# A change to a kernel

A Trainium2 kernel in raw Bass. Each change is traced through the code before it is run; then its result is given, and at the end why.

## The inputs

From the reference program:

~~~python
kernel_name = 'mk_adaln_d2_jaxref_r8_933be4'
~~~

The reference program's inputs, by name, type and shape:

~~~text
L0_attn_x: float32 [4, 1024, 128]
L0_attn_Wq: float32 [128, 128]
L0_attn_bq: float32 [128]
L0_attn_Wk: float32 [128, 128]
L0_attn_bk: float32 [128]
L0_attn_Wv: float32 [128, 128]
L0_attn_bv: float32 [128]
L0_attn_Wo: float32 [128, 128]
L0_attn_bo: float32 [128]
L0_ffn_gate_w: float32 [16, 128]
L0_ffn_gate_bias: float32 [16]
L0_ffn_w1: float32 [16, 64, 128]
L0_ffn_w2: float32 [16, 128, 64]
L0_ffn_w3: float32 [16, 64, 128]
L0_ffn_ws1: float32 [64, 128]
L0_ffn_ws2: float32 [128, 64]
L0_ffn_ws3: float32 [64, 128]
L0_c: float32 [4, 128]
L0_wmod: float32 [128, 768]
L1_attn_w_qkv: float32 [384, 128]
L1_attn_w_out: float32 [128, 128]
L1_ffn_wqkv: float32 [2, 128, 1536]
L1_ffn_q_scale: float32 [2, 64]
L1_ffn_k_scale: float32 [2, 64]
L1_ffn_wo: float32 [2, 512, 128]
L1_ffn_ln_g: float32 [2, 128]
L1_ffn_ln_b: float32 [2, 128]
L1_ffn_w1: float32 [2, 128, 682]
L1_ffn_b1: float32 [2, 682]
L1_ffn_w2: float32 [2, 341, 128]
L1_ffn_b2: float32 [2, 128]
L1_c: float32 [4, 128]
L1_wmod: float32 [128, 768]
~~~

## The kernel

This version passes the check below. Parts that the changes do not touch are left out, as marked.

~~~python
from contextlib import ExitStack
import numpy as np
import concourse.bass as bass
from concourse import mybir
F32 = mybir.dt.float32
BF16 = mybir.dt.bfloat16
F32R = mybir.dt.float32r
ALU = mybir.AluOpType
ACT = mybir.ActivationFunctionType
AX = mybir.AxisListType
P = 128
B, S, D = 4, 1024, 128
TB = S // P
NT = B * TB
# ... lines 15 to 21 left out
E, INTER, TOPK, NG, TOPG = 16, 64, 4, 4, 2
# ... lines 23 to 27 left out
DEPTH, H2, DH2, W2 = 2, 8, 64, 64
INNER = H2 * DH2
KEYS2 = 2 * W2
HID = int(D * 4 * 2 / 3)
HC = -(-HID // P)
class Signal:
    def __init__(self, sem, base=0):
        self.sem, self.base = sem, base
    def at(self, n):
        return self.base + n
# ... lines 38 to 56 left out
class Core:
# ... lines 58 to 62 left out
        self.ident = sb("ident", [P, P])
# ... lines 64 to 70 left out
        self.PS = ctx.enter_context(nc.psum_tensor("PS", [P, 8, 512], F32))
# ... lines 72 to 75 left out
        self.resid_done = signal("resid_done")
# ... lines 77 to 87 left out
    def bank(self, st, k, n=1):
# ... lines 89 to 114 left out
    def ln_transpose(self, pe, u, n, resid=None):
        for st in STREAMS:
            if resid is not None:
                pe.wait_ge(self.resid_done.sem, self.resid_done.at(resid + st))
# ... lines 119 to 132 left out
def setup(c, A):
    nc, X, PS, bank, ident, identb, signal = c.nc, c.X, c.PS, c.bank, c.ident, c.identb, c.counter
# ... lines 135 to 203 left out
def linear_attention(c, A, ex):
    nc, X, PS, bank, ident, identb, signal = c.nc, c.X, c.PS, c.bank, c.ident, c.identb, c.counter
    with ExitStack() as sc:
# ... lines 207 to 234 left out
        with nc.Block() as block:
# ... lines 236 to 311 left out
            def _(act):
                with act.Fori(0, 2) as bi:
# ... lines 314 to 330 left out
                    for st in STREAMS:
                        act.wait_ge(ctxT_psum.sem, ctxT_psum.at(2 * bi + st + 1))
                        act.activation(cxT[:, st, :], bank(st, 0)[:, 0:D], ACT.Copy).then_inc(ctxT_ready.sem, 1)
            @block.tensor
            def _(pe):
                pe.wait_ge(w_loaded.sem, 16 * 5)
                pe.wait_ge(consts.sem, 1)
                with pe.Fori(0, 2) as bi:
# ... lines 339 to 361 left out
                    for st in STREAMS:
                        pe.wait_ge(ctx_scaled.sem, ctx_scaled.at(2 * bi + st + 1))
                        pe.wait_ge(qT_ready.sem, qT_ready.at(4 * bi + 2 + st + 1))
                        pe.transpose(bank(st, 0)[:, 0:D], cx[:, st, :], ident[:, :]).then_inc(ctxT_psum.sem, 1)
# ... lines 366 to 384 left out
class Experts:
# ... lines 386 to 401 left out
    def split(self, pool):
        pool.wait_ge(self.loaded.sem, 16 * 5)
        for k, (w, hi, lo) in enumerate(((self.w1, self.w1_hi, self.w1_lo), (self.w3, self.w3_hi, self.w3_lo))):
            pool.tensor_copy(hi[:, :], w[:, :]).then_inc(self.w_split.sem, 1)
            pool.wait_ge(self.w_split.sem, self.w_split.at(2 * k + 1))
            pool.tensor_tensor(lo[:, :], w[:, :], hi[:, :], ALU.subtract).then_inc(self.w_split.sem, 1)
# ... lines 408 to 419 left out
def moe(c, A, ex):
    nc, X, PS, bank, ident, signal = c.nc, c.X, c.PS, c.bank, c.ident, c.counter
# ... lines 422 to 427 left out
    with ExitStack() as sc:
        def ssb(name, shape, dt=F32):
            return sc.enter_context(nc.sbuf_tensor(name, shape, dt))
        h_hi, h_lo = ssb("h_hi", [P, NT * P], F32R), ssb("h_lo", [P, NT * P], F32R)
# ... lines 432 to 452 left out
        def tile(r, st, i):
            return X[:, TB * r + G4 * st + i, :]
# ... lines 455 to 461 left out
        with nc.Block() as block:
# ... lines 463 to 480 left out
            def _(pool):
# ... lines 482 to 487 left out
                def split_h(r, st):
                    pool.wait_ge(hi_ready.sem, hi_ready.at(2 * r + st + 1))
                    pool.tensor_tensor(h_lo[:, tok(2 * r + st)], c.hT[:, st, :], h_hi[:, tok(2 * r + st)],
                                       ALU.subtract).then_inc(h_split.sem, 1)
                def weigh(s):
                    g, k = divmod(s, NU)
                    if k in (1, 1 + NJ // 2):
                        ready = comb_loaded[g % 2][k // (1 + NJ // 2)]
                        pool.wait_ge(ready.sem, ready.at(32 * (g // 2 + 1)))
                    if k:
                        pool.wait_ge(gated.sem, gated.at(s + 1))
                        pool.tensor_tensor(uu[:, s % 4, :], uu[:, s % 4, :], cb[:, g % 2, ORDER[k], :], ALU.mult)\
                            .then_inc(u_ready.sem, 1)
# ... lines 501 to 517 left out
            def _(pe):
# ... lines 519 to 536 left out
                def turn_comb(r):
# ... lines 538 to 540 left out
                    pe.transpose(PS[:, LB, 2 * P:3 * P], comb[:, :, :].rearrange("p e t -> p (e t)"),
                                 ident[:, :]).then_inc(combT_psum.sem, 1)
                def up(s):
                    g, j = s // NU, ORDER[s % NU]
                    if s % NU == 0:
                        pe.wait_ge(h_split.sem, h_split.at(g + 1))
                    if s >= 2:
                        pe.wait_ge(gated.sem, gated.at(s - 1))
                    cols = slice(j * P, (j + 1) * P)
                    for k, (hi, lo) in enumerate(((ex.w1_hi, ex.w1_lo), (ex.w3_hi, ex.w3_lo))):
                        out = PS[:, 2 * (s % 2) + k, :]
                        pe.matmul(out, hi[:, cols], h_hi[:, tok(g)], start=True, stop=False)
                        pe.matmul(out, hi[:, cols], h_lo[:, tok(g)], start=False, stop=False)
                        last = pe.matmul(out, lo[:, cols], h_hi[:, tok(g)], start=False, stop=True)
                    last.then_inc(up_ready.sem, 1)
# ... lines 556 to 591 left out
            def _(act):
                def whole(r, st):
                    n = 2 * r + st
                    act.wait_ge(c.xnT_ready.sem, c.xnT_ready.at(n + 1))
                    if r:
                        act.wait_ge(logit_ready.sem, logit_ready.at(r))
                        act.wait_ge(h_split.sem, h_split.at(n - 1))
                    act.activation(c.hT[:, st, :], PS[:, xbank(r, st), :], ACT.Identity, scale=c.modT[:, 0, 4, r:r + 1],
                                   bias=c.modT[:, 0, 3, r:r + 1]).then_inc(c.hT_ready.sem, 1)
# ... lines 601 to 609 left out
                def take_comb(r):
# ... lines 611 to 613 left out
                    act.activation(combT[:, :], PS[:, LB, 2 * P:3 * P], ACT.Copy).then_inc(combT_ready.sem, 1)
# ... lines 615 to 646 left out
            def _(dve):
# ... lines 648 to 663 left out
                def scores(r):
                    dve.wait_ge(tanh_ready.sem, tanh_ready.at(r + 1))
                    dve.tensor_scalar(score[:, :, :], th[:, :, :], 0.5, 0.5, ALU.mult, ALU.add).then_inc(scored.sem, 1)
                    dve.wait_ge(scored.sem, scored.at(r + 1))
                    steps(dve.tensor_tensor(biased[:, :, :], score[:, :, :], bc(ex.gbias[:, :], 1, TB), ALU.add))
                    steps(dve.tensor_reduce(gmax[:, :, :], biased[:, :, :].rearrange("p t (g e) -> p t g e", e=EG),
                                            AX.X, ALU.max))
# ... lines 671 to 751 left out
def windowed_attention(c, A, Z):
    nc, X, PS, ident, identb = c.nc, c.X, c.PS, c.ident, c.identb
    STEPS = 4
    U = B * TB
    with ExitStack() as sc:
# ... lines 757 to 779 left out
        TBANK, UBANK, FBANK = 4, 5, 7
# ... lines 781 to 788 left out
        u_psum, o_ready, oT_psum, oT_ready, y_ready = (signal("u_psum"), signal("o_ready"), signal("oT_psum"), signal("oT_ready"),
# ... lines 790 to 858 left out
        def tile(u):
            return u // B, u % B
        def xt(u):
            return X[:, TB * (u % B) + u // B, :]
        with nc.Block() as block:
            @block.gpsimd
            def _(pool):
# ... lines 866 to 881 left out
                def stream(w):
# ... lines 883 to 887 left out
                    chain(pool.tensor_scalar(zn[:, par, :], xt(w), zmeanvar[:, par, 0:1], zrstd[:, par, :],
                                             ALU.subtract, ALU.mult))
# ... lines 890 to 906 left out
            def _(dve):
# ... lines 908 to 912 left out
                def apply(v):
                    st = v % 2
                    dve.wait_ge(c.rstd_ready.sem, c.rstd_ready.at(v + 1))
                    dve.tensor_scalar(c.xn[:, st, 0, :], xt(v), c.meanvar[:, st, 0, 0:1], c.rstd[:, st, 0:1],
                                      ALU.subtract, ALU.mult).then_inc(c.xn_ready.sem, 1)
                def divide(w):
                    o = PS[:, UBANK + w % 2, 0:H1 * VW1].rearrange("p (h e) -> p h e", e=VW1)
                    dve.wait_ge(u_psum.sem, w + 1)
                    chain(dve.reciprocal(rz[:, :], o[:, :, DH1]))
                    dve.tensor_tensor(on[:, w % 2, :, :], o[:, :, 0:DH1], bc(rz[:, :], 2, DH1), ALU.mult).then_inc(o_ready.sem, 1)
                def resid(w):
# ... lines 924 to 933 left out
                def softmax(k):
# ... lines 935 to 942 left out
                    dve.tensor_tensor(out, s[:, :, :, 0:2 * W1], bc(mx[:, par, :, :], 3, 2 * W1), ALU.subtract)
                    dve.tensor_tensor(outp, s[:, :, :, 2 * W1:KEYS1], bc(mx[:, par, :, :], 3, PRE),
                                      ALU.subtract).then_inc(p_shifted.sem, 1)
# ... lines 946 to 950 left out
                for u in range(U):
                    for s in range(STEPS):
# ... lines 953 to 958 left out
                        elif s == 1 and u >= 2:
                            resid(u - 2)
                        elif s == 2 and u >= 1:
                            divide(u - 1)
                        elif s == 3 and u >= 2:
                            zstats(u - 2)
                resid(U - 2)
                zstats(U - 2)
                divide(U - 1)
                resid(U - 1)
# ... lines 969 to 971 left out
            def _(act):
# ... lines 973 to 977 left out
                def front_qkv(v):
# ... lines 979 to 982 left out
                    act.activation(q[:, b, :], PS[:, FBANK, 0:P], ACT.Copy, scale=float(DH1) ** -0.5)
                    if v >= 2:
                        act.wait_ge(kx_ready.sem, v - 1)
                    act.activation(kraw[:, v % 2, :], PS[:, FBANK, P:2 * P], ACT.Copy)
# ... lines 987 to 989 left out
                    act.activation(vv[0:W1, b, :, 1 - t % 2, 0:DH1], own[0:W1, :, :], ACT.Copy)
                    act.activation(vv[:, b, :, t % 2, 0:DH1], own, ACT.Copy).then_inc(qkv_evac.sem, 1)
                def take_o(w):
                    act.wait_ge(oT_psum.sem, w + 1)
                    act.activation(oT[:, w % 2, :], PS[:, UBANK + w % 2, OT0:OT0 + P], ACT.Copy).then_inc(oT_ready.sem, 1)
                def take_p(k):
                    act.wait_ge(pT_psum.sem, k + 1)
                    act.activation(pa[:, k % 2, :, :].rearrange("p j q -> p (j q)"), PS[:, TBANK, :], ACT.Copy).then_inc(pT_ready.sem, 1)
                def take_pre(g):
                    act.wait_ge(preT_psum.sem, g + 1)
                    act.activation(pb[:, g % 2, :], PS[:, FBANK, PRE0:PRE0 + P], ACT.Copy).then_inc(preT_ready.sem, 1)
# ... lines 1001 to 1012 left out
                for u in range(U):
                    for s in range(STEPS):
# ... lines 1015 to 1017 left out
                        elif s == 3 and u + 2 < U:
                            front_qkv(u + 2)
                        if k >= 1:
                            take_p(k - 1)
# ... lines 1022 to 1026 left out
                take_p(STEPS * U - 1)
# ... lines 1028 to 1030 left out
            def _(pe):
                def front_t(v):
# ... lines 1033 to 1035 left out
                    elif v >= 3:
                        pe.wait_ge(preT_ready.sem, 2 * (v - 2))
                    elif v == 2:
                        pe.wait_ge(qkv_evac.sem, v)
                    pe.transpose(PS[:, FBANK, 0:P], c.xn[:, v % 2, 0, :], ident[:, :]).then_inc(c.xnT_ready.sem, 1)
# ... lines 1041 to 1048 left out
                def scores(k):
                    u, s = k // STEPS, k % STEPS
                    t, b = tile(u)
                    g, e = s // 2, s % 2
                    if s == 0:
                        pe.wait_ge(kx_ready.sem, u + 1)
                    if k >= 2:
                        pe.wait_ge(p_shifted.sem, k - 1)
                    out = PS[:, 2 * (k % 2):2 * (k % 2) + 2, 0:2 * KEYS1].rearrange("p i (j k) -> p i j k", k=KEYS1)
                    for i in range(2):
                        pe.matmul(out[:, i, :, :], identb[:, :], bc(mask[:, min(t, 1), :], 1, 2), start=True, stop=True)
                    for rel in (True, False):
                        for blk in range(2):
                            rows = slice(blk * W1, (blk + 1) * W1)
                            slot = (t + 1 + blk) % 2
                            for i in range(2):
                                r = 32 * (2 * g + i)
                                kk = kx[r:r + 32, b, 2 * e:2 * e + 2, :]
                                if rel:
                                    kk = kk[:, :, 0:3 * W1].rearrange("p h (s k) -> p h s k", k=W1)[:, :, 0:2 + slot:1 + slot, :]
                                    o = out[rows, i, :, 0:2 * W1].rearrange("p j (s k) -> p j s k", s=2)
                                else:
                                    kk, o = kk[:, :, 3 * W1:3 * W1 + PRE], out[rows, i, :, 2 * W1:KEYS1]
                                last = pe.matmul(o, q[r:r + 32, b, rows], kk, start=False, stop=True, skip_group_check=True)
                    last.then_inc(s_ready.sem, 1)
                def transpose_p(k):
# ... lines 1075 to 1078 left out
                    for j in range(4):
                        last = pe.transpose(PS[:, TBANK, j * P:(j + 1) * P], pm[:, g % 2, 4 * (j // 2) + 2 * e + j % 2, :],
                                            ident[:, :])
                    last.then_inc(pT_psum.sem, 1)
                def transpose_pre(g):
                    u = g // 2
                    if g % 2 == 0:
                        if u + 2 < U:
                            pe.wait_ge(c.hT_ready.sem, c.hT_ready.at(u + 3))
                        elif g >= 1:
                            pe.wait_ge(preT_ready.sem, g)
                    elif u + 2 < U:
# ... lines 1091 to 1093 left out
                    pe.transpose(PS[:, FBANK, PRE0:PRE0 + P], pp[:, g % 2, :, :].rearrange("p h k -> p (h k)"), ident[:, :]).then_inc(preT_psum.sem, 1)
                def weigh(k):
                    u, s = k // STEPS, k % STEPS
                    t, b = tile(u)
                    g, e = s // 2, s % 2
                    ub = UBANK + u % 2
                    pe.wait_ge(pT_ready.sem, k + 1)
                    if s == 0 and u >= 2:
                        pe.wait_ge(c.resid_done.sem, c.resid_done.at(u - 1))
                    for j in range(4):
                        h = 8 * g + 4 * (j // 2) + 2 * e + j % 2
                        for r in range(0, P, 32):
                            pe.matmul(PS[r:r + 32, ub, h * VW1:(h + 1) * VW1], pa[:, k % 2, j, r:r + 32],
                                      vv[:, b, h, (t + 1 + r // W1) % 2, :], start=s == 0 and j == 0, stop=True,
                                      skip_group_check=True)
# ... lines 1109 to 1118 left out
                def turn_o(w):
                    pe.wait_ge(o_ready.sem, w + 1)
                    pe.transpose(PS[:, UBANK + w % 2, OT0:OT0 + P], on[:, w % 2, :, :].rearrange("p h e -> p (h e)"),
                                 ident[:, :]).then_inc(oT_psum.sem, 1)
                def project(w):
                    pe.wait_ge(oT_ready.sem, w + 1)
                    pe.matmul(PS[:, UBANK + w % 2, Y0:Y0 + D], oT[:, w % 2, :], wo[:, :], start=True, stop=True).then_inc(y_ready.sem, 1)
# ... lines 1126 to 1129 left out
                for u in range(U):
                    for s in range(STEPS):
                        k = STEPS * u + s
                        scores(k)
                        if s == 1 and u + 2 < U:
                            front_t(u + 2)
                        elif s == 3:
# ... lines 1137 to 1140 left out
                        elif s == 0 and u >= 2:
                            project(u - 2)
# ... lines 1143 to 1146 left out
                        if k >= 2:
                            weigh(k - 2)
# ... lines 1149 to 1151 left out
                project(U - 2)
                transpose_p(k - 1)
                transpose_pre(2 * U - 1)
                weigh(k - 2)
                weigh(k - 1)
                weigh_pre(2 * U - 1)
                turn_o(U - 1)
                project(U - 1)
        c.ln_advance(U)
        c.resid_done.base += U
def local_transformer(c, A, Z, out):
    nc, X, PS, ident, identb, signal = c.nc, c.X, c.PS, c.ident, c.identb, c.counter
    resid = c.resid_done
    nunits, G, FG = B * TB, TB, TB * HC
    half = D // 2
    with ExitStack() as sc:
# ... lines 1168 to 1170 left out
        w_hi, w_lo = ssb("wqkv_hi", [P, 3 * INNER], F32R), ssb("wqkv_lo", [P, 3 * INNER], F32R)
        h_hi, h_lo = ssb("e_h_hi", [P, 4, P], F32R), ssb("e_h_lo", [P, 4, P], F32R)
# ... lines 1173 to 1179 left out
        cos0 = ssb("cos0", [P, TB, 2, DH2])
        sin0 = ssb("sin0", [P, TB, 2, DH2])
        cosl = ssb("cosl", [P, TB, 2, DH2])
        sinl = ssb("sinl", [P, TB, 2, DH2])
# ... lines 1184 to 1186 left out
        zs = ssb("zs", [P, B, D])
# ... lines 1188 to 1195 left out
        kT = ssb("e_kT", [P, B, 4, 3 * W2])
# ... lines 1197 to 1208 left out
        whi_ready, wlo_ready, el_ready = signal("whi_ready"), signal("wlo_ready"), signal("el_ready")
        consts, cos_done, qk_taken, ev_psum = signal("e_consts"), signal("cos_done"), signal("qk_taken"), signal("ev_psum")
        qkv_loaded, w_loaded, tables_ready = signal("e_qkv_loaded"), signal("e_loaded"), signal("tables_ready")
        filled, masked, zeroed, wo_loaded = signal("e_filled"), signal("e_masked"), signal("e_zeroed"), signal("e_wo_loaded")
        zs_loaded = [signal(f"zs_loaded{b}") for b in range(B)]
        zsT_psum, eh_ready, eqkv_ready, v_evac, sq_ready = (signal("zsT_psum"), signal("eh_ready"), signal("eqkv_ready"),
                                                            signal("ev_evac"), signal("sq_ready"))
        ss_ready, rn_ready, qk_normed, rot_ready = signal("ss_ready"), signal("rn_ready"), signal("qk_normed"), signal("rot_ready")
        qk_ready, qkT_psum, qkT_ready = signal("qk_ready"), signal("qkT_psum"), signal("qkT_ready")
        s_ready, max_ready, p_exp = signal("e_s_ready"), signal("e_max_ready"), signal("e_p_exp")
        pT_psum, pT_ready, o_psum = signal("e_pT_psum"), signal("e_pT_ready"), signal("e_o_psum")
        o_ready, oT_psum, oT_ready, y_ready = signal("e_o_ready"), signal("e_oT_psum"), signal("e_oT_ready"), signal("e_y")
        zg_loaded = [signal(f"zg_loaded{k}") for k in range(2)]
        fstat_ready, frstd_ready, fxn_ready = signal("fstat_ready"), signal("frstd_ready"), signal("fxn_ready")
        fxT_psum, fT_ready = signal("fxT_psum"), signal("fT_ready")
        ag_ready, gelu_ready, u_ready = signal("ag_ready"), signal("gelu_ready"), signal("fu_ready")
        fy_ready, fy_taken, fz_done = signal("f_y"), signal("fy_taken"), signal("fz_done")
        x_gated, x_done, out_stored = signal("x_gated"), signal("x_done"), signal("out_stored")
        SBANK, TBANK, OBANK, QBANK, VBANK, XBANK = 0, 2, 3, 5, 7, 4
        def tile(v):
            return v // B, v % B
        def n(L, v):
            return nunits * L + v + 1
        def f(L, g):
            return G * L + g + 1
        def has(v):
            return 0 <= v < nunits
        def front(L):
# ... lines 1237 to 1242 stand in the diff
            @block.sync
            def _(sp):
                def load(L, v):
                    t, b = tile(v)
                    at = TB * b + t
                    if n(L, v) > B:
                        sp.wait_ge(zsT_psum.sem, zsT_psum.at(n(L, v) - B))
                    if L:
                        sp.wait_ge(fz_done.sem, fz_done.at(f(L - 1, t)))
                    sp.dma_start(zs[:, b, 0:half], Z[:, at, 0:half]).then_inc(zs_loaded[b].sem, 16)
                    sp.dma_start(zs[1:P, b, half:D], Z[0:P - 1, at, half:D]).then_inc(zs_loaded[b].sem, 16)
                    before = Z[P - 1:P, at - 1, half:D] if t else zero[0:1, 0, :]
                    sp.dma_start(zs[0:1, b, half:D], before).then_inc(zs_loaded[b].sem, 16)
                def load_group(L, g):
                    tiles = Z[:, :, :].rearrange("p (b t) d -> p b t d", t=TB)
                    sp.wait_ge(resid.sem, resid.at(n(L, B * g + B - 1)))
# ... lines 1259 to 1262 left out
                    for b in range(B):
                        before = Z[P - 1:P, TB * b + g - 1, half:D] if g else zero[0:1, b, :]
# ... lines 1265 to 1272 left out
                def load_output(L):
                    if L:
                        sp.wait_ge(y_ready.sem, y_ready.at(nunits * L))
# ... lines 1276 to 1284 left out
                def store(t):
                    sp.wait_ge(x_done.sem, x_done.at(t + 1))
                    sp.dma_start(out[:, P * t:P * (t + 1), :].rearrange("b p d -> p b d"),
                                 X[:, :, :].rearrange("p (b t) d -> p b t d", t=TB)[:, :, t, :]).then_inc(out_stored.sem, 16)
                for L in range(DEPTH):
# ... lines 1290 to 1298 left out
                    for u in range(nunits):
# ... lines 1300 to 1303 left out
                        if u == nunits // 2:
# ... lines 1305 to 1320 left out
            def _(pool):
# ... lines 1322 to 1336 left out
                def tables(L, k):
                    h = DH2 // 2
                    if k == 0:
                        pool.wait_ge(qkv_loaded.sem, qkv_loaded.at(16 * 3 * (L + 1)))
                        pool.wait_ge(cos_done.sem, cos_done.at(nunits * L))
                    pool.wait_ge(fxn_ready.sem, fxn_ready.at(f(L - 1, k + 1)))
                    if k == 0:
                        pool.tensor_tensor(sinl[:, :, :, h:], sin0[:, :, :, 0:h], bc(qks[:, :, h:], 1, TB), ALU.mult)
                    elif k == 1:
                        pool.tensor_tensor(sinl[:, :, :, 0:h], sin0[:, :, :, h:], bc(qks[:, :, 0:h], 1, TB), ALU.mult)
                    else:
                        pool.tensor_tensor(cosl[:, :, :, :], cos0[:, :, :, :], bc(qks[:, :, :], 1, TB),
                                           ALU.mult).then_inc(tables_ready.sem, 1)
                        pool.wait_ge(tables_ready.sem, tables_ready.at(L + 1))
                def split_weights(L, k):
                    pool.wait_ge(whi_ready.sem, whi_ready.at(3 * L + k + 1))
                    pool.tensor_tensor(w_lo[:, third(k)], wqkv[:, third(k)], w_hi[:, third(k)], ALU.subtract).then_inc(wlo_ready.sem, 1)
# ... lines 1354 to 1361 left out
                pool.memset(kT[:, :, :, 2 * W2:3 * W2], 0.0).then_inc(filled.sem, 1)
                pool.wait_ge(tables_ready.sem, tables_ready.at(1))
                for L in range(DEPTH):
                    for u in front(L):
                        attend(L, u)
                    for u in range(nunits):
                        if u == nunits - 3:
# ... lines 1369 to 1381 left out
            def _(dve):
                steps, hd = Steps(dve, c.dve_step), DH2 // 2
                def resid_sum(L, v):
                    t, b = tile(v)
                    dve.wait_ge(y_ready.sem, y_ready.at(n(L, v)))
                    z = Z[:, TB * b + t, :]
                    dve.tensor_tensor(z, z, PS[:, VBANK, 0:D], ALU.add).then_inc(resid.sem, 1)
                def divide(L, v, h):
                    dve.wait_ge(o_psum.sem, o_psum.at(2 * n(L, v) - 1 + h))
                    o = PS[:, OBANK + h, 0:4 * (DH2 + 1)].rearrange("p (i e) -> p i e", e=DH2 + 1)
                    steps(dve.reciprocal(rz[:, h, :], o[:, :, DH2]))
                    if n(L, v) > 2 and h == 0:
                        dve.wait_ge(oT_psum.sem, oT_psum.at(n(L, v) - 2))
                    dve.tensor_tensor(on[:, v % 2, 4 * h:4 * h + 4, :], o[:, :, 0:DH2], bc(rz[:, h, :], 2, DH2),
# ... lines 1396 to 1402 stand in the diff
                        dve.wait_ge(p_exp.sem, p_exp.at(2 * (n(L, v) - 2)))
                    s = PS[:, SBANK:SBANK + 2, :].rearrange("p r (j k) -> p r j k", k=2 * W2)
                    dve.tensor_reduce(mx[:, v % 2, :, :], s, AX.X, ALU.max, negate=True).then_inc(max_ready.sem, 1)
# ... lines 1406 to 1409 left out
                def clamp(L, v):
                    dve.wait_ge(ss_summed.sem, ss_summed.at(n(L, v)))
                    dve.tensor_tensor(ss[:, v % 2, :], ss[:, v % 2, :], tiny[:, :], ALU.max).then_inc(ss_ready.sem, 1)
                def norm(L, v):
                    dve.wait_ge(qk_taken.sem, qk_taken.at(2 * n(L, v)))
# ... lines 1415 to 1422 left out
                def rotated(L, v):
                    dve.wait_ge(rot_ready.sem, rot_ready.at(n(L, v)))
                    dve.wait_ge(cos_done.sem, cos_done.at(n(L, v)))
                    to, x, y = (a.rearrange("p s h e -> p (s h) e") for a in (qk[:, v % 4, :, :, :], cq[:, :, :, :], rot[:, :, :, :]))
                    dve.tensor_tensor(to[:, :, 0:hd], x[:, :, 0:hd], y[:, :, hd:], ALU.add)
                    dve.tensor_tensor(to[:, :, hd:], x[:, :, hd:], y[:, :, 0:hd], ALU.add).then_inc(qk_ready.sem, 1)
                def attend(L, u):
# ... lines 1430 to 1433 left out
                    if u == nunits - 3:
# ... lines 1435 to 1438 left out
                        norm(L, u + 2)
                        by_cosine(L, u + 2)
                    if has(u + 3):
# ... lines 1442 to 1453 stand in the diff
                    dve.wait_ge(zg_loaded[g % 2].sem, zg_loaded[g % 2].at(16 * (2 + B) * (G // 2 * L + g // 2 + 1)))
                    for b in range(B):
                        last = dve.bn_stats(c.stat6[:, g % 2, b, :], zg[:, g % 2, b, :])
# ... lines 1457 to 1460 left out
                def apply(L, g):
# ... lines 1462 to 1464 left out
                    for b in range(B):
                        last = dve.tensor_scalar(c.xn[:, g % 2, b, :], zg[:, g % 2, b, :], c.meanvar[:, g % 2, b, 0:1],
                                                 c.rstd[:, g % 2, b:b + 1], ALU.subtract, ALU.mult)
# ... lines 1468 to 1475 left out
                def add(L, g):
                    dve.wait_ge(fy_ready.sem, fy_ready.at(f(L, g)))
                    z = Z[:, :, :].rearrange("p (b t) d -> p b t d", t=TB)[:, :, g, :]
                    dve.tensor_tensor(z, z, PS[:, XBANK, :].rearrange("p (b d) -> p b d", d=D), ALU.add).then_inc(fy_taken.sem, 1)
                    dve.wait_ge(fy_taken.sem, fy_taken.at(f(L, g)))
                    dve.tensor_tensor(z, z, bc(b2[:, :], 1, B), ALU.add).then_inc(fz_done.sem, 1)
                def add_out(g):
                    z, x = (a[:, :, :].rearrange("p (b t) d -> p b t d", t=TB)[:, :, g, :] for a in (Z, X))
# ... lines 1484 to 1490 left out
                for k in range(3):
                    dve.wait_ge(whi_ready.sem, whi_ready.at(k + 1))
                    dve.tensor_tensor(w_lo[:, third(k)], wqkv[:, third(k)], w_hi[:, third(k)], ALU.subtract).then_inc(wlo_ready.sem, 1)
                dve.wait_ge(consts.sem, 48)
                dve.tensor_copy(mask[:, :, :], mask32[:, :, :]).then_inc(masked.sem, 1)
                dve.tensor_tensor(cosl[:, :, :, :], cos0[:, :, :, :], bc(qks[:, :, :], 1, TB), ALU.mult)
                dve.tensor_tensor(sinl[:, :, :, hd:], sin0[:, :, :, 0:hd], bc(qks[:, :, hd:], 1, TB), ALU.mult)
                dve.tensor_tensor(sinl[:, :, :, 0:hd], sin0[:, :, :, hd:], bc(qks[:, :, 0:hd], 1, TB),
                                  ALU.mult).then_inc(tables_ready.sem, 1)
                dve.wait_ge(tables_ready.sem, tables_ready.at(1))
                for L in range(DEPTH):
                    for u in front(L):
                        attend(L, u)
                    for u in range(nunits):
                        attend(L, u)
                        if u == nunits - 4:
                            stats(L, 0)
                        if u == nunits - 3:
                            stats(L, 1)
                    attend(L, nunits)
                    resid_sum(L, nunits - 1)
# ... lines 1512 to 1529 left out
                add_out(G - 1)
                c.dve_step.base += steps.k
            @block.scalar
# ... lines 1533 to 1539 stand in the diff
                        if L:
# ... lines 1541 to 1547 stand in the diff
                    act.wait_ge(qk_taken.sem, qk_taken.at(2 * n(L, v)))
                    if n(L, v) > 1:
                        act.wait_ge(ss_summed.sem, ss_summed.at(n(L, v) - 1))
                    act.activation(sq[:, :, :].rearrange("p s e -> p (s e)"),
                                   qk[:, v % 4, :, :, :].rearrange("p s h e -> p (s h e)"), ACT.Square).then_inc(sq_ready.sem, 1)
                def values(L, v):
                    t, b = tile(v)
                    own = PS[:, VBANK, :].rearrange("p (h e) -> p h e", e=DH2)
# ... lines 1556 to 1560 left out
                    act.activation(vv[0:W2, b, :, 1 - t % 2, 0:DH2], own[0:W2, :, :], ACT.Copy)
                    act.activation(vv[:, b, :, t % 2, 0:DH2], own, ACT.Copy).then_inc(v_evac.sem, 1)
                def take_qk(L, v):
                    t, b = tile(v)
                    act.wait_ge(qkT_psum.sem, qkT_psum.at(n(L, v)))
                    act.activation(qT[:, v % 2, :, :].rearrange("p j q -> p (j q)"), PS[:, QBANK, :], ACT.Copy)
                    own = kT[:, b, :, :].rearrange("p j (s k) -> p j s k", k=W2)[:, :, 0:2 + t % 2:1 + t % 2, :]
                    act.activation(own, PS[:, QBANK + 1, :].rearrange("p (j s k) -> p j s k", s=2, k=W2),
                                   ACT.Copy).then_inc(qkT_ready.sem, 1)
                def take_o(L, v):
                    act.wait_ge(oT_psum.sem, oT_psum.at(n(L, v)))
                    act.activation(oT[:, v % 2, :, :].rearrange("p j q -> p (j q)"), PS[:, VBANK, :],
                                   ACT.Copy).then_inc(oT_ready.sem, 1)
                def exponent(L, v, h, r):
                    if h == 0 and r == 0:
                        act.wait_ge(max_ready.sem, max_ready.at(n(L, v)))
                    if n(L, v) > 2 and r == 0:
                        act.wait_ge(pT_psum.sem, pT_psum.at(2 * (n(L, v) - 2) - 1 + h))
                    for j in range(2):
                        at = 2 * h + j
                        last = act.activation(pm[:, v % 2, h, r, j, :], PS[:, SBANK + r, at * KEYS2:(at + 1) * KEYS2], ACT.Exp,
                                              bias=mx[:, v % 2, r, at:at + 1])
                    if r == 1:
                        last.then_inc(p_exp.sem, 1)
                def take_p(L, v, h):
# ... lines 1586 to 1619 stand in the diff
                        act.wait_ge(w_loaded.sem, w_loaded.at(16 * 5 * (L + 1)))
                    act.activation(fT[:, g % 2, :], PS[:, XBANK if g else QBANK, :], ACT.Identity, scale=lnp[:, 1:2],
                                   bias=lnp[:, 0:1]).then_inc(fT_ready.sem, 1)
                def gelu(L, g, j):
# ... lines 1624 to 1631 left out
                for L in range(DEPTH):
                    for u in front(L):
                        attend(L, u)
                    for u in range(nunits):
                        attend(L, u)
                    attend(L, nunits)
                    take_o(L, nunits - 1)
                    for g in range(G):
                        if L + 1 < DEPTH and lead(g) is not None:
                            features(L + 1, lead(g) + 4)
                        gelu(L, g, 0)
                        gelu(L, g, 1)
                        if g + 1 < G:
                            whole(L, g + 1)
                        gelu(L, g, 2)
                        if L + 1 < DEPTH and g < 3:
                            round_weights(L + 1, g)
                        if L + 1 < DEPTH and lead(g) is not None:
                            attend(L + 1, lead(g))
            @block.tensor
# ... lines 1652 to 1673 stand in the diff
                def project_v(L, v):
                    if has(v - 5):
                        pe.wait_ge(resid.sem, resid.at(n(L, v - 5)))
                    elif has(v - 1):
                        pe.wait_ge(v_evac.sem, v_evac.at(n(L, v - 1)))
                    elif L:
                        pe.wait_ge(resid.sem, resid.at(nunits * L))
                    if v == 0:
                        pe.wait_ge(wlo_ready.sem, wlo_ready.at(3 * L + 3))
                    project(PS[:, VBANK, :], v, 2).then_inc(ev_psum.sem, 1)
                def turn_qk(L, v):
                    pe.wait_ge(qk_ready.sem, qk_ready.at(n(L, v)))
                    if has(v + 3):
                        pe.wait_ge(qk_taken.sem, qk_taken.at(2 * n(L, v + 3)))
                    for s in range(2):
                        for j in range(4):
# ... lines 1690 to 1698 stand in the diff
                        pe.wait_ge(u_ready.sem, u_ready.at(FG * L))
                    else:
                        pe.wait_ge(masked.sem, masked.at(1))
                        pe.wait_ge(filled.sem, filled.at(2))
# ... lines 1703 to 1708 stand in the diff
                            for r in range(2):
                                head = slice(64 * r, 64 * r + 64)
                                k = kT[head, b, j, :].rearrange("p (s k) -> p s k", k=W2)[:, 0:2 + slot:1 + slot, :]
                                last = pe.matmul(to[rows, r, j, :].rearrange("p (s k) -> p s k", k=W2), qT[head, v % 2, j, rows], k,
                                                 start=False, stop=True, skip_group_check=True)
                    last.then_inc(s_ready.sem, 1)
                def turn_p(L, v, h):
                    pe.wait_ge(p_exp.sem, p_exp.at(2 * n(L, v) - 1 + h))
                    if n(L, v) > 1 or h:
                        pe.wait_ge(pT_ready.sem, pT_ready.at(2 * n(L, v) - 2 + h))
                    for i in range(4):
                        last = pe.transpose(PS[:, TBANK, i * P:(i + 1) * P], pm[:, v % 2, h, i // 2, i % 2, :], ident[:, :])
                    last.then_inc(pT_psum.sem, 1)
                def weigh(L, v, h):
                    t, b = tile(v)
                    pe.wait_ge(pT_ready.sem, pT_ready.at(2 * n(L, v) - 1 + h))
                    if v >= 1:
                        pe.wait_ge(o_ready.sem, o_ready.at(2 * n(L, v - 1) - 1 + h))
                    elif L:
                        pe.wait_ge(fy_taken.sem, fy_taken.at(G * L))
                    for i in range(4):
                        at = 2 * (i % 2) + i // 2
                        for blk in range(2):
                            rows = slice(blk * W2, (blk + 1) * W2)
                            last = pe.matmul(PS[rows, OBANK + h, at * (DH2 + 1):(at + 1) * (DH2 + 1)], pa[:, h, i, rows],
                                             vv[:, b, 4 * h + at, (t + 1 + blk) % 2, :], start=True, stop=True)
                    last.then_inc(o_psum.sem, 1)
                def turn_o(L, v):
                    pe.wait_ge(o_ready.sem, o_ready.at(2 * n(L, v)))
                    if has(v + 4):
                        pe.wait_ge(v_evac.sem, v_evac.at(n(L, v + 4)))
                    elif v >= 1:
                        pe.wait_ge(resid.sem, resid.at(n(L, v - 1)))
                    for j in range(4):
                        last = pe.transpose(PS[:, VBANK, j * P:(j + 1) * P],
                                            on[:, v % 2, 2 * j:2 * j + 2, :].rearrange("p h e -> p (h e)"), ident[:, :])
                    last.then_inc(oT_psum.sem, 1)
                def project_o(L, v):
                    pe.wait_ge(oT_ready.sem, oT_ready.at(n(L, v)))
                    if v == 0:
                        pe.wait_ge(wo_loaded.sem, wo_loaded.at(16 * (L + 1)))
                    for j in range(4):
# ... lines 1751 to 1780 stand in the diff
                    pe.wait_ge(fxn_ready.sem, fxn_ready.at(f(L, g)))
                    if g == 0:
                        pe.wait_ge(qkT_ready.sem, qkT_ready.at(n(L, nunits - 1)))
                    elif g == 1:
                        pe.wait_ge(o_ready.sem, o_ready.at(2 * n(L, nunits - 1)))
                    else:
                        pe.wait_ge(fy_taken.sem, fy_taken.at(f(L, g - 2)))
                    for b in range(B):
                        last = pe.transpose(PS[:, XBANK if g else QBANK, b * P:(b + 1) * P], c.xn[:, g % 2, b, :], ident[:, :])
                    last.then_inc(fxT_psum.sem, 1)
                def up(L, g, j):
                    k = HC * (f(L, g) - 1) + j
                    if j == 0:
                        pe.wait_ge(fT_ready.sem, fT_ready.at(f(L, g)))
                    if g == 0 and j == 0:
                        pe.wait_ge(w_loaded.sem, w_loaded.at(16 * 5 * (L + 1)))
                        pe.wait_ge(p_exp.sem, p_exp.at(2 * n(L, nunits - 1)))
                    elif g == 0 and j == 1:
                        pe.wait_ge(pT_ready.sem, pT_ready.at(2 * n(L, nunits - 1)))
                        pe.wait_ge(o_ready.sem, o_ready.at(2 * n(L, nunits - 1) - 1))
                    else:
                        pe.wait_ge(u_ready.sem, u_ready.at(k - 1))
                    for i in range(2):
                        last = pe.matmul(PS[:, 2 * (k % 2) + i, :], w1[:, HC * i + j, :], fT[:, g % 2, :], start=True, stop=True)
                    last.then_inc(ag_ready.sem, 1)
                def down(L, g):
# ... lines 1807 to 1809 left out
                    for b in range(B):
                        for j in range(HC):
                            last = pe.matmul(PS[:, XBANK, b * P:(b + 1) * P], uu[:, g % 2, j, b * P:(b + 1) * P], w2[:, j, :],
# ... lines 1813 to 1815 left out
                for L in range(DEPTH):
                    for u in front(L):
                        attend(L, u)
                    for u in range(nunits):
                        attend(L, u)
                    attend(L, nunits)
                    turn_o(L, nunits - 1)
                    project_o(L, nunits - 1)
                    for g in range(G):
                        if g:
                            up(L, g, 0)
                            down(L, g - 1)
                        up(L, g, 1)
                        if g + 1 < G:
                            turn_x(L, g + 1)
                        up(L, g, 2)
# ... lines 1832 to 1848 left out
def constants():
# ... lines 1850 to 1870 left out
    xpos = base[None, :] ** ((pos - f(S // 2)) / f(W2 // 2))[:, None]
# ... lines 1872 to 1874 left out
    for name, tab in (("c_cos", cos), ("c_sin", sin)):
        both = np.stack([f(8.0) * tab * xpos, tab / xpos], 1).astype(f)
        c[name] = both.reshape(TB, P, 2, DH2).transpose(1, 0, 2, 3)
    c["c_mask1"] = np.where(np.stack([first, other], 1), 0.0, NEG).astype(np.float32)
    return c
def moe_layout(i):
    none = np.zeros((P - INTER, D), np.float32)
    up = lambda w, ws: np.concatenate([w.reshape(E * INTER, D), ws, none], 0).T
    down = np.concatenate([i["L0_ffn_w2"].transpose(0, 2, 1).reshape(E * INTER, D), i["L0_ffn_ws2"].T, none], 0)
    return {"gwT": i["L0_ffn_gate_w"].T, "L0_ffn_gate_bias": i["L0_ffn_gate_bias"],
            "w1T": up(i["L0_ffn_w1"], i["L0_ffn_ws1"]), "w3T": up(i["L0_ffn_w3"], i["L0_ffn_ws3"]),
# ... lines 1886 to 1922 left out
~~~

## The check

Each version is built for the chip and then run in the instruction-level simulator with its race detector on. The run must end, and the outputs must be finite and agree with the reference within bounds. A version can fail by a data race, a semaphore race, a deadlock, NaN or inf, wrong values, a read of memory that it has not written, or a refusal by the build. The simulator fills memory that was never written with NaN and refuses most reads of bytes that still belong to an earlier tile. The race detector takes semaphore waits and drains, with what follows from them, as order. Queue order serves between TensorE's matmuls and transposes, except in the row-tile case below; on another engine it does not order a compute instruction's write after an earlier compute instruction's read, whatever the distance. It also counts as data races, when nothing orders them, two engines on one PSUM bank and 32-partition quadrant, reads included; two matmuls from different row tiles of one tiling mode into one bank and quadrant; and two Pool instructions in which different Q7 cores both read or both write the same 16 partitions, the cores being counted from each operand's start partition. A wait on an engine's compute instruction covers its earlier compute instructions. Most reads of SBUF or PSUM bytes last written under another tensor's name are refused, padding included.

## Change 1, to the kernel above

~~~diff
--- before.py
+++ after.py
@@ -1237,6 +1237,8 @@
             return range(-4, 0) if L == 0 else range(0)
         def lead(g):
             return g - 7 if 3 <= g <= 6 else None
+        def turned_z(L, v):
+            return PS[:, QBANK, 3 * P:4 * P] if L and v < 5 else PS[:, OBANK, 3 * P:4 * P]
         def third(k):
             return slice(k * INNER, (k + 1) * INNER)
         with nc.Block() as block:
@@ -1396,7 +1398,7 @@
                                       ALU.mult).then_inc(o_ready.sem, 1)
                 def low(L, v):
                     dve.wait_ge(eh_ready.sem, eh_ready.at(n(L, v)))
-                    dve.tensor_tensor(h_lo[:, v % 4, :], PS[:, QBANK, 0:P], h_hi[:, v % 4, :], ALU.subtract).then_inc(el_ready.sem, 1)
+                    dve.tensor_tensor(h_lo[:, v % 4, :], turned_z(L, v), h_hi[:, v % 4, :], ALU.subtract).then_inc(el_ready.sem, 1)
                 def maxima(L, v):
                     dve.wait_ge(s_ready.sem, s_ready.at(n(L, v)))
                     if n(L, v) > 2:
@@ -1442,12 +1444,11 @@
                         square_sums(L, u + 3)
                     if has(u - 1):
                         divide(L, u - 1, 0)
+                        divide(L, u - 1, 1)
+                    if has(u + 3):
+                        clamp(L, u + 3)
                     if has(u + 2):
                         rotated(L, u + 2)
-                    if has(u + 3):
-                        clamp(L, u + 3)
-                    if has(u - 1):
-                        divide(L, u - 1, 1)
                     if has(u - 2):
                         resid_sum(L, u - 2)
                 def stats(L, g):
@@ -1533,7 +1534,7 @@
             def _(act):
                 def features(L, v):
                     act.wait_ge(zsT_psum.sem, zsT_psum.at(n(L, v)))
-                    act.activation(h_hi[:, v % 4, :], PS[:, QBANK, 0:P], ACT.Copy).then_inc(eh_ready.sem, 1)
+                    act.activation(h_hi[:, v % 4, :], turned_z(L, v), ACT.Copy).then_inc(eh_ready.sem, 1)
                 def round_weights(L, k):
                     if k == 0:
                         act.wait_ge(qkv_loaded.sem, qkv_loaded.at(16 * 3 * (L + 1)))
@@ -1541,7 +1542,7 @@
                             act.wait_ge(ev_psum.sem, ev_psum.at(nunits * L))
                     act.activation(w_hi[:, third(k)], wqkv[:, third(k)], ACT.Copy).then_inc(whi_ready.sem, 1)
                 def take_features(L, v, s):
-                    act.wait_ge(eqkv_ready.sem, eqkv_ready.at(2 * n(L, v) - 1 + s))
+                    act.wait_ge(eqkv_ready.sem, eqkv_ready.at(2 * n(L, v) - s))
                     act.activation(qk[:, v % 4, s, :, :].rearrange("p h e -> p (h e)"), PS[:, QBANK + s, :],
                                    ACT.Copy).then_inc(qk_taken.sem, 1)
                 def squares(L, v):
@@ -1586,34 +1587,33 @@
                     act.wait_ge(pT_psum.sem, pT_psum.at(2 * n(L, v) - 1 + h))
                     act.activation(pa[:, h, :, :].rearrange("p j q -> p (j q)"), PS[:, TBANK, :], ACT.Copy).then_inc(pT_ready.sem, 1)
                 def attend(L, u):
+                    if has(u + 4) and (u >= 0 or L == 0):
+                        features(L, u + 4)
+                    if has(u - 1):
+                        take_p(L, u - 1, 0)
+                    if has(u + 3):
+                        squares(L, u + 3)
+                    if u == nunits - 1:
+                        whole(L, 0)
                     if has(u + 4):
-                        if u >= 0 or L == 0:
-                            features(L, u + 4)
-                        take_features(L, u + 4, 0)
+                        take_features(L, u + 4, 1)
                     if has(u):
                         exponent(L, u, 0, 0)
                     if has(u + 4):
-                        take_features(L, u + 4, 1)
+                        take_features(L, u + 4, 0)
                     if has(u - 1):
-                        take_p(L, u - 1, 0)
-                    if has(u):
-                        exponent(L, u, 0, 1)
+                        take_p(L, u - 1, 1)
                     if has(u + 2):
                         values(L, u + 2)
-                    if u == nunits - 1:
-                        whole(L, 0)
-                    if has(u - 1):
-                        take_p(L, u - 1, 1)
                     if has(u):
                         exponent(L, u, 1, 0)
+                        exponent(L, u, 0, 1)
                     if has(u - 2):
                         take_o(L, u - 2)
                     if has(u):
                         exponent(L, u, 1, 1)
                     if has(u + 1):
                         take_qk(L, u + 1)
-                    if has(u + 4):
-                        squares(L, u + 4)
                 def whole(L, g):
                     act.wait_ge(fxT_psum.sem, fxT_psum.at(f(L, g)))
                     if g == 0:
@@ -1652,22 +1652,28 @@
             def _(pe):
                 def turn_z(L, v):
                     t, b = tile(v)
-                    if has(v - 4):
+                    if has(v - 6):
+                        pe.wait_ge(o_ready.sem, o_ready.at(2 * n(L, v - 6) - 1))
+                    elif L and has(v - 4):
                         pe.wait_ge(qkT_ready.sem, qkT_ready.at(n(L, v - 4)))
-                    elif has(v - 1):
+                    elif L and has(v - 1):
                         pe.wait_ge(qk_taken.sem, qk_taken.at(2 * n(L, v - 1)))
                     elif L:
                         pe.wait_ge(qkT_ready.sem, qkT_ready.at(nunits * L))
                         pe.wait_ge(fT_ready.sem, fT_ready.at(G * (L - 1) + 1))
                     pe.wait_ge(zs_loaded[b].sem, zs_loaded[b].at(48 * (TB * L + t + 1)))
-                    pe.transpose(PS[:, QBANK, 0:P], zs[:, b, :], ident[:, :]).then_inc(zsT_psum.sem, 1)
+                    pe.transpose(turned_z(L, v), zs[:, b, :], ident[:, :]).then_inc(zsT_psum.sem, 1)
                 def project(to, v, k):
                     pe.matmul(to, h_hi[:, v % 4, :], w_hi[:, third(k)], start=True, stop=False)
                     pe.matmul(to, h_hi[:, v % 4, :], w_lo[:, third(k)], start=False, stop=False)
                     return pe.matmul(to, h_lo[:, v % 4, :], w_hi[:, third(k)], start=False, stop=True)
                 def project_qk(L, v):
                     pe.wait_ge(el_ready.sem, el_ready.at(n(L, v)))
-                    for s in range(2):
+                    if has(v - 4):
+                        pe.wait_ge(qkT_ready.sem, qkT_ready.at(n(L, v - 4)))
+                    elif has(v - 1):
+                        pe.wait_ge(qk_taken.sem, qk_taken.at(2 * n(L, v - 1)))
+                    for s in (1, 0):
                         if v == 0:
                             pe.wait_ge(wlo_ready.sem, wlo_ready.at(3 * L + s + 1))
                         project(PS[:, QBANK + s, :], v, s).then_inc(eqkv_ready.sem, 1)
@@ -1690,9 +1696,8 @@
                             last = pe.transpose(PS[:, QBANK + s, j * P:(j + 1) * P],
                                                 qk[:, v % 4, s, 2 * j:2 * j + 2, :].rearrange("p h e -> p (h e)"), ident[:, :])
                     last.then_inc(qkT_psum.sem, 1)
-                def scores(L, v):
+                def hide(L, v):
                     t, b = tile(v)
-                    pe.wait_ge(qkT_ready.sem, qkT_ready.at(n(L, v)))
                     if v >= 1:
                         pe.wait_ge(p_exp.sem, p_exp.at(2 * n(L, v - 1)))
                     elif L:
@@ -1703,6 +1708,10 @@
                     to = PS[:, SBANK:SBANK + 2, :].rearrange("p r (j k) -> p r j k", k=2 * W2)
                     for r in range(2):
                         pe.matmul(to[:, r, :, :], identb[:, :], bc(mask[:, min(t, 1), :], 1, 4), start=True, stop=True)
+                def scores(L, v):
+                    t, b = tile(v)
+                    pe.wait_ge(qkT_ready.sem, qkT_ready.at(n(L, v)))
+                    to = PS[:, SBANK:SBANK + 2, :].rearrange("p r (j k) -> p r j k", k=2 * W2)
                     for j in range(4):
                         for blk in range(2):
                             rows, slot = slice(blk * W2, (blk + 1) * W2), (t + 1 + blk) % 2
@@ -1751,30 +1760,34 @@
                         last = pe.matmul(PS[:, VBANK, 0:D], oT[:, v % 2, j, :], wo[:, j, :], start=(j == 0), stop=(j == 3))
                     last.then_inc(y_ready.sem, 1)
                 def attend(L, u):
+                    if u == 0 and L:
+                        hide(L, 0)
                     if has(u):
                         scores(L, u)
+                    if u == nunits:
+                        up(L, 0, 0)
                     if has(u + 4):
                         project_qk(L, u + 4)
-                    if u == nunits:
-                        up(L, 0, 0)
-                    if has(u - 1):
-                        turn_p(L, u - 1, 0)
-                    if has(u + 2):
-                        project_v(L, u + 2)
                     if u == nunits - 1:
                         turn_x(L, 0)
                     if has(u - 1):
                         turn_p(L, u - 1, 1)
+                    if has(u + 2):
+                        project_v(L, u + 2)
+                    if has(u - 1):
+                        weigh(L, u - 1, 0)
                     if has(u + 1):
                         turn_qk(L, u + 1)
-                    if has(u - 1):
-                        weigh(L, u - 1, 0)
                     if has(u - 2):
                         turn_o(L, u - 2)
                     if has(u - 1):
                         weigh(L, u - 1, 1)
+                    if has(u):
+                        turn_p(L, u, 0)
                     if has(u - 2):
                         project_o(L, u - 2)
+                    if has(u + 1) and (u >= 0 or L == 0):
+                        hide(L, u + 1)
                     if has(u + 5):
                         turn_z(L, u + 5)
                 def turn_x(L, g):
~~~

### Trace

1. The diff, hunk by hunk.
- `turned_z(L, v)`: new helper; bank 5 (QBANK) columns 384:512 if `L and v < 5`, else bank 3 (OBANK) columns 384:512.
- DVE `low`: reads `turned_z`.
- DVE `attend`: order becomes divide 0, divide 1, clamp, rotated, resid_sum.
- ACT `features`: reads `turned_z`.
- ACT `take_features`: `eqkv_ready` count becomes `2n - s`.
- ACT `attend`: reordered; `squares` moves to the next step as u+3; `take_features` runs s=1, then s=0.
- PE `turn_z`: waits on `o_ready` for v ≥ 6; `project_qk`: takes over the bank 5/6 waits, runs s in (1, 0).
- PE `hide`: mask matmuls into banks 0, 1 split from `scores`.
- PE `attend`: reordered; `turn_p(u, 0)` and `hide(u+1)` come at the end of step u.

2. Counts. `eqkv_ready`: s=1 gives 2n-1, s=0 gives 2n, which matches `2n - s`. `qk_taken` still reaches 2n after both halves. At v=0, s=1 waits `wlo_ready` 3L+2, which covers third 1 and third 0. `p_exp` increments come from exponent(0,1), then (1,1), so h=0 is 2n-1 as `turn_p` expects. `turn_p` order is (u,0), (u,1) in the next step, and `take_p` follows it. The counts agree.

3. Bank 3 is now shared by `turn_z`, `features`, `low`, `weigh(h=0)` and `divide(h=0)`. The Trainium skill, "PSUM — Partial Sum Buffer", states that two engines on one bank and quadrant collide even on disjoint columns. Columns 0:260 and 384:512 are disjoint, so order is the only question.
- `turn_z(v)` is last in PE step u = v-5; `weigh(u-1, 0)` is earlier on TensorE. The wait `o_ready.at(2*n(v-6)-1)` is `divide(u-1, 0)`. At v=6, u=1: value 1, divide(0,0). Ordered.
- `features(v)` waits `zsT_psum`; `low(v)` waits `eh_ready`.
- Next writer `weigh(u, 0)` in step u+1 follows `project_qk(u+5)`, which waits `el_ready.at(n(v))`. That covers `low(v)` and, through `eh_ready`, `features(v)`.
- `divide(u, 0)` waits `o_psum` of that weigh.
- Last trip: v=31 at u=26, `project_qk(31)` at u=27. `up(L,0,1)` has k odd and writes banks 2, 3, after `o_ready.at(2n(31)-1)`.

4. L=0, v<6 has no bank wait in `turn_z`. The previous readers `features(v-1)` and `low(v-1)` are covered by `project_qk(v-1)` in the same step. At v=5 (u=0) no weigh has run yet. The line issuing `turn_z(0, 0)` is left out. At L=1, v=5, u=0: `elif L and has(v-4)` waits `qkT_ready` of v=1 and writes bank 3. Earlier users of bank 3 are the layer-0 `up` results; `hide(1,0)` at the top of step 0 waits `u_ready.at(FG*L)`, which follows them.

5. Is that v=5 wait satisfiable? `take_qk(1,1)` is last in ACT step 0, needing `turn_qk(1)` in PE step 0, earlier than `turn_z`. It also needs exponent(0), which needs `scores(0)`. No cycle.

6. Banks 5 and 6. `project_qk(v)` in step u waits `qkT_ready` of v-4 = u, the `take_qk` read. `turn_qk(u+1)` waits `qk_taken.at(2n(u+4))`. At L=1, v<5, `turn_z` writes bank 5 after the old waits; `project_qk` overwrites it after `el_ready`. For L=1, v=4 (PE u=-1) it waits `qkT_ready` of v=0, as before. `project_qk(1,0)` has no bank wait, but `turn_z(1,0)` precedes it with `qkT_ready.at(32)` and `fT_ready`. At u=31, `turn_x(L,0)` waits `qkT_ready.at(n(31))`; no later `turn_qk` exists, and ACT `whole(L,0)` reads after `fxT_psum`.

7. Deadlock, steady step u.
- ACT `features(u+4)` needs PE step u-1's end; `take_p(u-1,0)` needs `turn_p(u-1,0)` from PE step u-1.
- `squares(u+3)` waits `ss_summed` of u+2, summed in step u-1. The engine and lines of `square_sums` are left out; it is called in DVE step u, before the divides.
- PE `project_qk(u+4)` needs `low(u+4)`, whose place in DVE `attend` is left out.
- `turn_p(u-1,1)` needs `p_exp` from ACT step u-1 and `take_p(u-1,0)`. `take_p(u-1,1)` follows it.
- `project_v(u+2)` needs `resid(u-3)`, DVE step u-1. `values(u+2)` follows it.
- `turn_qk(u+1)` needs `rotated(u+1)` from DVE step u-1 and both `take_features(u+4)`; the second sits after exponent(u,0,0), needing `maxima(u)`, needing `scores(u)`, first on PE.
- `turn_o(u-2)` needs `values(u+2)`, which does not depend on it. `take_o(u-2)` follows exponent(u,0,1).
- `turn_p(u,0)` needs exponent(u,0,1). `project_o` needs `take_o`. `hide(u+1)` needs exponent(u,1,1), after `take_o(u-2)`, needing `turn_o`, already issued.
- `turn_z(u+5)` needs `divide(u-1,0)`, after `weigh(u-1,0)`.
Every chain points backwards.

8. At u=31, ACT `whole(L,0)` now precedes exponent(31). It needs `turn_x(L,0)`, needing `fxn_ready` of group 0: `stats(L,0)` at u=28 needs `resid` of v=3. The place of `apply` is left out; PE's `turn_x` still follows `scores(31)` and now precedes only more work. `up(L,0,0)` at u=32 waits `p_exp.at(2n(31))` before writing banks 0, 1.

9. Accumulation bits. Is any bank-0/1 `start=True` placed between `hide(v)` and `scores(v)`? For L=0, `hide(0)` runs at u=-1, followed by `turn_z` into bank 3 only. For L=1, `hide(1,0)` is issued at u=0, after the feed-forward `up` calls, and is skipped at u=-1. The transpose into bank 3 clears bits there, but every `weigh` matmul has `start=True`. The two row tiles of `scores` write banks 0 and 1 separately.

10. SBUF reuse.
- `pa[:, 0]`: `take_p(u,0)` overwrites after `turn_p(u,0)`, which follows `weigh(u-1,0)` on TensorE. `pa[:, 1]`: `turn_p(u-1,1)` follows `weigh(u-2,1)`. Both are covered by `pT_psum`.
- Bank 2: `turn_p(u,0)` waits `pT_ready` 2n-2, `take_p(u-1,1)`.
- `h_hi` slot v%4: `features(u+4)` overwrites slot u; `project_v(u)` ran in step u-2, before `turn_z(u+4)`. `low(u)` is covered by `el_ready`.
- `qk` slot: `take_features(u+4)` overwrites slot u, read by `turn_qk(u)` in step u-1, covered by `eqkv_ready`.
- `squares(u+3)` reads `qk` before `norm`/`rotated(u+3)` in step u+1; `clamp` waits `ss_summed`, downstream of `sq_ready`.
- `qT`/`kT`: `take_qk(u+1)` follows `turn_qk(u+1)`, after `scores(u)`.
- `vv`: `values(u+2)` writes batch (u+2)%4, last read by `weigh(u-2, 1)` in step u-1, before `project_v(u+2)`; its waits are left out.
- `mx` slot: `maxima` keeps its `p_exp` wait.
- `rz[:, h]` is separate per half.

11. Bank 4. At L=1, g≥1 `turn_x` into XBANK waits `o_ready.at(2n(31))`, unchanged. Bank 7: `turn_o(u-2)` waits `v_evac` of u+2; `project_v(u+3)` waits `resid(u-2)`; PE order project_v, turn_o, project_o is kept.

12. No race, cycle or lost accumulation follows from the printed lines. The riskiest new access is the `turn_z` transpose into bank 3, closed by `pe.wait_ge(o_ready.sem, o_ready.at(2 * n(L, v - 6) - 1))` before it and by `el_ready` in `project_qk` after it. The forecast is a pass.

Verdict before the run: it passes the check (chance of passing: 72 in 100).

### Result

The version passed the check. It also gave the right result on a Trainium2 chip.

## Why change 1 passed

A near version failed with a data race:

~~~text
PsumBankConflict: PSUM bank conflict (core 0): DVE READ(PS) and the earlier PE WRITE(PS) both use PSUM bank 7, partitions 0-31, and nothing orders them: the earlier instruction is PE instruction #5363 and engine DVE is only synchronized with PE instructions through #5360.
Prior Instruction I-17073 :  PE Matmult wait:S[zs_loaded3]>=96 out=[dt.float32@PS_set+3840:[[4096, 128], [1, 128]]] in=[dt.float32@ident_set:[[128, 128], [1, 128]], dt.float32@zs_set+384:[[512, 128], [1, 128]]] start_tensor_calc=True stop_tensor_calc=True is_transpose=True tile_size=(128, 128) tile_position=(0, 0)  update:S[zsT_psum]++1
[cut]
~~~

From that version to this one (the hunks that bear on the fault; 3 others are left out):

~~~diff
--- before.py
+++ after.py
@@ -1225,5 +1225,5 @@
         fy_ready, fy_taken, fz_done = signal("f_y"), signal("fy_taken"), signal("fz_done")
         x_gated, x_done, out_stored = signal("x_gated"), signal("x_done"), signal("out_stored")
-        SBANK, TBANK, OBANK, QBANK, VBANK, XBANK, ZCOL = 0, 2, 3, 5, 7, 4, 2 * P
+        SBANK, TBANK, OBANK, QBANK, VBANK, XBANK = 0, 2, 3, 5, 7, 4
         def tile(v):
             return v // B, v % B
@@ -1238,4 +1238,6 @@
         def lead(g):
             return g - 7 if 3 <= g <= 6 else None
+        def turned_z(L, v):
+            return PS[:, QBANK, 3 * P:4 * P] if L and v < 5 else PS[:, OBANK, 3 * P:4 * P]
         def third(k):
             return slice(k * INNER, (k + 1) * INNER)
@@ -1651,10 +1653,15 @@
                 def turn_z(L, v):
                     t, b = tile(v)
-                    if has(v - 3) and not has(v - 7):
-                        pe.wait_ge(v_evac.sem, v_evac.at(n(L, v - 3)))
-                    elif L and v == 0:
-                        pe.wait_ge(resid.sem, resid.at(nunits * L))
+                    if has(v - 6):
+                        pe.wait_ge(o_ready.sem, o_ready.at(2 * n(L, v - 6) - 1))
+                    elif L and has(v - 4):
+                        pe.wait_ge(qkT_ready.sem, qkT_ready.at(n(L, v - 4)))
+                    elif L and has(v - 1):
+                        pe.wait_ge(qk_taken.sem, qk_taken.at(2 * n(L, v - 1)))
+                    elif L:
+                        pe.wait_ge(qkT_ready.sem, qkT_ready.at(nunits * L))
+                        pe.wait_ge(fT_ready.sem, fT_ready.at(G * (L - 1) + 1))
                     pe.wait_ge(zs_loaded[b].sem, zs_loaded[b].at(48 * (TB * L + t + 1)))
-                    pe.transpose(PS[:, VBANK, ZCOL:ZCOL + P], zs[:, b, :], ident[:, :]).then_inc(zsT_psum.sem, 1)
+                    pe.transpose(turned_z(L, v), zs[:, b, :], ident[:, :]).then_inc(zsT_psum.sem, 1)
                 def project(to, v, k):
                     pe.matmul(to, h_hi[:, v % 4, :], w_hi[:, third(k)], start=True, stop=False)
~~~

The riskiest place is the bank that `turn_z` transposes into. The rule comes from the Trainium skill, "PSUM — Partial Sum Buffer": two engines on one bank and quadrant collide even on disjoint columns. The message applies the same rule.

The near version wrote `PS[:, VBANK, ZCOL:ZCOL + P]`; the printed offset 3840 is 7·512 + 256. `zs_loaded3 >= 96` gives b=3, t=1, L=0, so v=7, the first v above 2 at which `has(v - 3) and not has(v - 7)` drops the bank wait. If the near version has this version's PE `attend` order (three of its hunks are not printed), that transpose ends PE step 2, after `project_o(0, 0)` and the two `hide` matmuls, which fits #5360 and #5363. The unnamed DVE read is likely `resid_sum`, reading `PS[:, VBANK, 0:D]` after `y_ready` alone, so nothing orders it against the transpose.

Here `turned_z` leaves bank 7. At v=7 it names bank 3, which DVE also reads in `divide(L, v, 0)`. The line `pe.wait_ge(o_ready.sem, o_ready.at(2 * n(L, v - 6) - 1))`, value 3, holds the transpose until `divide(0, 1, 0)` is done. In the other direction, `project_qk` waits `el_ready`, so `features` and `low` finish before the next `weigh` writes bank 3. Bank 3 without the `o_ready` wait: not run.

The trace in hindsight. Step 3 decided it: it named the bank 3 sharing and both closing waits.

Step 11 is false in "g≥1 `turn_x` into XBANK waits `o_ready.at(2n(31))`": only `g == 1` has that wait, in both layers; g ≥ 2 waits `fy_taken.at(f(L, g - 2))`. The verdict did not depend on it.

Left-out lines carried parts of step 4 (the issue of `turn_z(0, 0)`), steps 6 and 9 (PE's layer-1 lead steps), step 7 (`low`, `square_sums`), step 8 (`apply`) and step 10 (the waits of `values`). The pass settles these for the check: no deadlock and no race there.

To carry over. When a TensorE write moves into spare columns of a PSUM bank already in use, list every ScalarE and VectorE access to that bank. For each trip, find one wait that puts the write after the last such access and one that puts the next write after the new readers.
